# A change to a kernel

A Trainium2 kernel in raw Bass. Each change is traced through the code before it is run; then its result is given, and at the end why.

## The inputs

From the reference program:

~~~python
kernel_name = 'mk_sandwich_d1_jaxref_r8_66b27e'
_drawn_inputs = setup_inputs
def setup_inputs(seed: int=0):
    np.random.seed(seed)
    _w = jnp.asarray
    def _L0_attn_setup():
        import jax, jax.numpy as jnp
        import numpy as np
        H = 16
        HD = 64
        W = 128
        G = 32
        EPS = 1e-06
        NEG = -1e+30
        key = jax.random.key(seed)
        ks = jax.random.split(key, 7)
        B, S, D = (1, 1024, 128)
        inner = H * HD
        s = 0.02
        return {'x': jax.random.normal(ks[0], (B, S, D), jnp.float32), 'norm_w': jnp.ones((D,), jnp.float32), 'w_q': jax.random.normal(ks[1], (D, inner), jnp.float32) * s, 'w_k': jax.random.normal(ks[2], (D, inner), jnp.float32) * s, 'w_v': jax.random.normal(ks[3], (D, inner), jnp.float32) * s, 'w_out': jax.random.normal(ks[4], (inner, D), jnp.float32) * s, 'scorer_w': jax.random.normal(ks[5], (D, 1), jnp.float32) * s, 'scorer_b': jnp.zeros((1,), jnp.float32)}
    _L0_attn_in = _L0_attn_setup()
    def _L0_ffn_setup():
        import jax, jax.numpy as jnp
        import numpy as np
        NUM_EXPERTS = 8
        CAPACITY = 80
        key = jax.random.key(seed)
        ks = jax.random.split(key, 5)
        D, E, F = (128, NUM_EXPERTS, 512)
        inputs = jax.random.normal(ks[0], (2, 256, D), dtype=jnp.float32)
        gate_w = jax.random.normal(ks[1], (D, E), dtype=jnp.float32) * 0.02
        gate_b = jnp.zeros((E,), dtype=jnp.float32)
        w1 = jax.random.normal(ks[2], (E, D, F), dtype=jnp.float32) * 0.02
        b1 = jnp.zeros((E, F), dtype=jnp.float32)
        w2 = jax.random.normal(ks[3], (E, F, D), dtype=jnp.float32) * 0.02
        b2 = jnp.zeros((E, D), dtype=jnp.float32)
        return {'inputs': inputs, 'gate_w': gate_w, 'gate_b': gate_b, 'w1': w1, 'b1': b1, 'w2': w2, 'b2': b2}
    _L0_ffn_in = _L0_ffn_setup()
    _d = {'L0_attn_x': _L0_attn_in['x'], 'L0_attn_norm_w': _L0_attn_in['norm_w'], 'L0_attn_w_q': _L0_attn_in['w_q'], 'L0_attn_w_k': _L0_attn_in['w_k'], 'L0_attn_w_v': _L0_attn_in['w_v'], 'L0_attn_w_out': _L0_attn_in['w_out'], 'L0_attn_scorer_w': _L0_attn_in['scorer_w'], 'L0_attn_scorer_b': _L0_attn_in['scorer_b'], 'L0_ffn_gate_w': _L0_ffn_in['gate_w'], 'L0_ffn_gate_b': _L0_ffn_in['gate_b'], 'L0_ffn_w1': _L0_ffn_in['w1'], 'L0_ffn_b1': _L0_ffn_in['b1'], 'L0_ffn_w2': _L0_ffn_in['w2'], 'L0_ffn_b2': _L0_ffn_in['b2']}
    _x0 = _d['L0_attn_x']
    _d['L0_attn_x'] = jax.random.normal(jax.random.fold_in(jax.random.key(seed), 1), (1, 2048, 128), dtype=_x0.dtype)
    del _x0
    return _d
def setup_inputs(seed=0):
    import zlib
    import numpy as np
    out = dict(_drawn_inputs(seed))
    spreads = {'L0_attn_norm_w': (1.0, 0.2),
     'L0_ffn_gate_b': (0.0, 0.1),
     'L0_ffn_b1': (0.0, 0.1),
     'L0_ffn_b2': (0.0, 0.1)}
    factors = {'L0_attn_w_q': 3.087, 'L0_attn_w_k': 3.775}
    for name, (base, spread) in spreads.items():
        noise = np.random.default_rng([zlib.crc32(name.encode()), seed]).standard_normal(out[name].shape)
        drawn = base * np.exp(spread * noise) if base else spread * noise
        out[name] = jnp.asarray(drawn.astype(out[name].dtype))
    for name, factor in factors.items():
        out[name] = (out[name] * factor).astype(out[name].dtype)
    return out
~~~

## The kernel

This version passes the check below. Parts that the changes do not touch are left out, as marked.

~~~python
from contextlib import ExitStack
import concourse.bass as bass
from concourse import mybir
def build(nc, x, norm_w, w_q, w_k, w_v, w_out, scorer_w, scorer_b, gate_w, gate_b, w1, b1, w2, b2, out):
    f32, f16, u32 = mybir.dt.float32, mybir.dt.float16, mybir.dt.uint32
    ALU, ACT, AX = mybir.AluOpType, mybir.ActivationFunctionType, mybir.AxisListType
    RED = bass.bass_isa.ReduceOp
    P = 128
    S, D = x.shape[1], x.shape[2]
    INNER = w_q.shape[1]
    HD = 64
    H = INNER // HD
    NW = S // P
    G = 32
    K1 = P + G
    CH = INNER // P
    GRP = 4
    NG = H // GRP
    E, F = w1.shape[0], w1.shape[2]
    CAP = 80
    SLOTS = E * CAP
    FC = F // P
    NEG = -2e38
    RMS_EPS, LN_EPS = 1e-6, 1e-5
    WS = 16.0
    EXPONENT = 0x7F800000
    ctx = ExitStack()
    with ctx:
        def sb(name, shape, dt=f32):
            return ctx.enter_context(nc.sbuf_tensor(name, shape, dt))
        def sem(name):
            return ctx.enter_context(nc.semaphore(name))
        X = sb("X", [P, NW, D])
# ... lines 34 to 44 stand in the diff
        w1_sb, w2_sb = sb("w1_sb", [P, E, F]), sb("w2_sb", [P, E, FC, D])
        W1H, W1L = (t[:].rearrange("p (e f) -> p e f", f=F) for t in (WPH, WPL))
        b1r, b1c, b2b = sb("b1r", [E * FC, P]), sb("b1c", [P, E * FC]), sb("b2b", [P, E, D])
        ident = sb("ident", [P, P])
# ... lines 49 to 55 left out
        mhalf = sb("mhalf", [P, NW])
        half_of = sb("half_of", [P, 2])
        zero_row = sb("zero_row", [1, D])
        epscol = sb("epscol", [P, 1])
        idle_p, idle_q, idle_v, idle_w = (sb(n, [P, 1]) for n in ("idle_p", "idle_q", "idle_v", "idle_w"))
# ... lines 61 to 69 stand in the diff
        gteq = sb("gteq", [P, NW, 2])
        gteq16, gtex16 = sb("gteq16", [P, NW, 2], f16), sb("gtex16", [P, NW, 2], f16)
        PAD = 64
        pfa, pfb = sb("pfa", [P, PAD + NW * E]), sb("pfb", [P, PAD + NW * E])
        tot16, ngt, need = sb("tot16", [P, 1], f16), sb("ngt", [P, 1]), sb("need", [P, 1])
        keq, kslot, gslot = (sb(n, [P, NW]) for n in ("keq", "kslot", "gslot"))
        OH = sb("OH", [P, NW, G], f16)
# ... lines 77 to 86 stand in the diff
        SM, PR = sb("SM", [P, 2, GRP, K1]), sb("PR", [P, 2, GRP, K1])
        SM_flat = SM[:].rearrange("p a h k -> p (a h k)")
        tall = SM_flat[:, 0:NW * G]
        OHN = SM_flat[:, NW * G:2 * NW * G].rearrange("p (w g) -> p w g", g=G)
        mn, ssum, rinv = (sb(n, [P, 2, GRP]) for n in ("mn", "ssum", "rinv"))
# ... lines 92 to 95 left out
        OTH, OTL = sb("OTH", [P, CH, P], f16), sb("OTL", [P, CH, P], f16)
        R = sb("R", [P, D])
        ra = sb("ra", [P, D])
        X1 = sb("X1", [P, NW, D])
        s1, m1, v1, r1 = sb("s1", [P, 6]), sb("m1", [P, 2]), sb("v1", [P, 1]), sb("r1", [P, 1])
# ... lines 101 to 113 left out
        Y = X
        OUT = XN
        ps = [ctx.enter_context(nc.psum_tensor(f"ps{i}", [P, 512], f32)) for i in range(8)]
        SB_, PJ = [ps[0], ps[1]], [ps[2], ps[3]]
# ... lines 118 to 123 stand in the diff
        (ld_small, ld_w, ld_moe, top_out, top_in, zrow_out, eo_out, gathered, s_out) = map(
            sem, ("ld_small", "ld_w", "ld_moe", "top_out", "top_in", "zrow_out", "eo_out", "gathered", "s_out"))
        (c_pool, c_wmax, c_wred, c_wsc, c_wh, c_wl, c_stat, c_rstd, c_g, c_gh, c_gl, c_gt, c_gth, c_gtl) = map(
# ... lines 127 to 141 stand in the diff
         disp_done, dt_hi, dt_lo, h_done, h_act, h_sum, e_done, eo_sb, idx_ready, w1_hi, w1_lo, fin_var, fin_rstd,
         fin_mul, fin_add) = map(
            sem, ("t_ready", "tl_ready", "th_ready", "tt_done", "tt_sb", "lg_done", "m_ready", "lm_ready",
                  "le_ready", "mcum", "sec_ready", "disp_done", "dt_hi", "dt_lo", "h_done", "h_act", "h_sum", "e_done",
                  "eo_sb", "idx_ready", "w1_hi", "w1_lo", "fin_var", "fin_rstd", "fin_mul", "fin_add"))
# ... lines 147 to 160 stand in the diff
        def place(seq, name, w):
            if isinstance(w, int):
                return seq.index((w, name))
            per = seq.index((2, name)) - seq.index((1, name))
            assert all(seq.index((i, name)) == seq.index((1, name)) + per * (i - 1) for i in range(1, NW - 1))
            return w * per + (seq.index((1, name)) - per)
        def unit_no(name, w):
            return place(order, name, w)
        def unit_bank(name, w):
            return PJ[order.index((w if isinstance(w, int) else 2, name)) % 2]
        def wait_split(eng, name, w):
            if name[0] == "v":
                eng.wait_ge(unit_hi, place(order, name, w) + 1)
            else:
                eng.wait_ge(unit_lo, place(order_lo, name, w) + 1)
# ... lines 176 to 184 left out
        with nc.Block() as block:
            @block.sync
            def _(sp):
                for i in range(NW // XL):
                    sp.dma_start(X[:, i * XL:(i + 1) * XL, :], x_v[:, i * XL:(i + 1) * XL, :]).then_inc(ld_x[i], 16)
                for i, w in enumerate((w_q, w_k, w_v)):
                    sp.dma_start(WF[i], w).then_inc(ld_w, 16)
                sp.dma_start(WF[3].rearrange("p (c d) -> p c d", d=D),
                             w_out.rearrange("(c p) d -> p c d", p=P)).then_inc(ld_w, 16)
# ... lines 194 to 210 left out
            def _(pool):
# ... lines 212 to 243 left out
                for i in range(2):
                    pool.wait_ge(c_stat, i + 1)
                    dst = (rstd, rms)[i]
# ... lines 247 to 272 stand in the diff
                    pool.wait_ge(eps_added, n)
                    g.tensor_tensor(r[:], vt[:], mhalf[:, 0:1], ALU.pow).then_inc(ln_rstd, 1)
                def split_v(half, unit, readers, splits_before):
                    v_s = slice(half * 512, (half + 1) * 512)
                    pool.wait_ge(unit_hi, unit + 1)
                    if readers is not None:
                        pool.wait_ge(pv_done, readers)
                        pool.wait_ge(v_split, splits_before)
                    g.tensor_tensor(idle_q[:], mhalf[:, 0:1], mhalf[:, 0:1], ALU.add)
                    g.tensor_scalar(VH[:, v_s], VF[:, v_s], 1.0, None, ALU.mult).then_inc(v_head, 1)
# ... lines 283 to 312 stand in the diff
                    body(w)
                body(NW - 1, last=True)
                ln_pow(2 * NW - 1, m1, v1, r1)
                add_x(NW)
                ln_pow(2 * NW, m2, v2, r2)
                for i in range(4):
# ... lines 319 to 321 left out
                    g.tensor_tensor(TL[:, q, :], T[:, q, :], TH[:, q, :], ALU.subtract).then_inc(tl_ready, 1)
# ... lines 323 to 329 left out
                for i in range(NW // XL):
                    c = slice(i * XL, (i + 1) * XL)
                    pool.wait_ge(fin_var, i + 1)
                    g.tensor_tensor(rstd[:, c], vtmp[:, c], mhalf[:, c], ALU.pow).then_inc(fin_rstd, 1)
            @block.scalar
            def _(act):
                a_ = nc.scalar
                act.dma_start(nwcol[:], norm_w.rearrange("(p a) -> p a", a=1)).then_inc(ld_small, 16)
# ... lines 338 to 347 left out
                act.dma_start(b2b[:], b2.rearrange("(a e) d -> a (e d)", a=1).partition_broadcast(P)
                              .rearrange("p a (e d) -> p (a e) d", e=E)).then_inc(ld_small, 16)
                act.wait_ge(c_g, 1)
# ... lines 351 to 360 stand in the diff
                def dest(name):
# ... lines 362 to 368 stand in the diff
                act.wait_ge(c_vg, 1)
                for half in range(2):
                    for i in range(GRP):
                        src = PT if half == 0 else OB
# ... lines 373 to 375 left out
                last.then_inc(c_vgh, 1)
                def exps(w, j):
                    act.wait_ge(scores_read, w * 4 + (j + 1))
                    if not at_start(w, j):
                        act.wait_ge(rinv_ready, w * 4 + (j - 1))
                        act.wait_ge(pg_ready, w * 4 + (j - 1))
                        act.wait_ge(pt_done, w * 4 + (j - 1))
                    p = j % 2
                    for i in range(GRP):
                        last = a_.activation(PR[:, p, i, :], SM[:, p, i, :], ACT.Exp, bias=mn[:, p, i:i + 1], scale=-1.0,
                                             accum_out=ssum[:, p, i:i + 1])
                    last.then_inc(exp_done, 1)
                def body(w, first=False):
                    for j in range(NG):
# ... lines 390 to 393 left out
                        if not at_start(w, j):
                            act.wait_ge(pv_done, w * 4 + (j - 1))
                        act.wait_ge(pt_done, w * 4 + (j + 1))
                        a_.activation(PTH[:, p].rearrange("p h n -> p (h n)"), PTB[p][:], ACT.Copy).then_inc(pt_hi, 1)
                        act.wait_ge(ptg_done, w * 4 + (j + 1))
                        a_.activation(PGH[:, p], PTG[:, 0:P], ACT.Copy).then_inc(ptg_hi, 1)
                        for name in units(w, j):
                            if name == "v1" and not first:
# ... lines 402 to 413 stand in the diff
                with act.Fori(1, NW - 1) as w:
                    body(w)
                body(NW - 1)
                head_of(unit_no("oT1", NW), dest("oT1"), unit_bank("oT1", NW))
                act.wait_ge(t_ready, NW)
                for i in range(4):
                    q = slice(i * NW // 4, (i + 1) * NW // 4)
                    a_.activation(TH[:, q, :], T[:, q, :], ACT.Copy).then_inc(th_ready, 1)
                for i in range(4):
                    act.wait_ge(tt_done, i + 1)
# ... lines 424 to 430 stand in the diff
                a_.activation(DTH[:, 0:512], ps[0][:], ACT.Copy).then_inc(dt_hi, 1)
                a_.activation(DTH[:, 512:SLOTS], ps[1][:, 0:SLOTS - 512], ACT.Copy).then_inc(dt_hi, 1)
                for e in range(E):
# ... lines 434 to 437 left out
            def _(dve):
                v = nc.vector
                chain = [0]
                def link(ins):
                    chain[0] += 1
                    ins.then_inc(dve_chain, 1)
                    dve.wait_ge(dve_chain, chain[0])
# ... lines 445 to 452 left out
                v.tensor_scalar(vtmp[:], mv[:, :, 1], LN_EPS, None, ALU.add).then_inc(c_stat, 1)
# ... lines 454 to 456 left out
                v.tensor_scalar(vtmp[:], rms[:], RMS_EPS, None, ALU.add).then_inc(c_stat, 1)
# ... lines 458 to 461 left out
                dve.wait_ge(c_rstd, 2)
                for w in range(NW):
                    last = v.tensor_scalar(GF[:, w, :], XN[:, w, :], rms[:, w:w + 1], None, ALU.mult)
# ... lines 465 to 504 stand in the diff
                    link(v.max(t16[:, 8 * r:8 * r + 8], srow[:]))
                    if r < G // 8 - 1:
                        link(v.match_replace(srow[:], t16[:, 8 * r:8 * r + 8], srow[:], -3e38))
                dve.sem_inc(c_t16, 1)
                def rest_of(unit, dst, hi, bank):
                    dve.wait_ge(unit_hi, unit + 1)
                    v.tensor_tensor(dst, bank[:], hi, ALU.subtract).then_inc(unit_lo, 1)
# ... lines 512 to 521 stand in the diff
                    if r < G // 8 - 1:
                        link(v.match_replace(tall[:], tmax[:], tall[:], -3e38))
                v.tensor_scalar(gteq[:, :, 0], scol[:], tmax[:, 7:8], None, ALU.is_gt)
# ... lines 525 to 539 left out
                v.tensor_copy(gtex16[:].rearrange("p w e -> p (w e)"), pf[:, PAD - 2:PAD + 2 * NW - 2]).then_inc(c_sel, 1)
                dve.wait_ge(c_cum, 1)
# ... lines 542 to 552 left out
                dve.sem_inc(c_oh, 1)
                link(v.tensor_tensor(OHN[:], OH[:], ntok[:].unsqueeze(2).broadcast_to([P, NW, G]), ALU.mult))
                link(v.tensor_reduce(gi_c[:], OHN[:].rearrange("p w g -> p g w"), AX.X, ALU.add))
                v.tensor_copy(gi_s[:], gi_c[:]).then_inc(c_gi, 1)
                dve.wait_ge(c_gir, 1)
                link(v.tensor_copy(gi_c[:], MISC[:, 256:256 + G]))
                link(v.tensor_tensor(GM[:], gi_c[:].unsqueeze(1).broadcast_to([P, NW, G]),
                                     ntok[:].unsqueeze(2).broadcast_to([P, NW, G]), ALU.is_gt))
                link(v.tensor_scalar(GM[:], GM[:], NEG, None, ALU.mult))
# ... lines 562 to 571 stand in the diff
                        src = PT if half == 0 else OB
                        dst = (slice(i * G, (i + 1) * G), slice(half * 2, half * 2 + 2), slice(i * HD, (i + 1) * HD))
                        last = v.tensor_tensor(
# ... lines 575 to 580 stand in the diff
                    if j == 0:
                        if not (isinstance(w, int) and w == 0):
                            dve.wait_ge(scores_read, w * 4)
                        v.tensor_copy(mask[:, P:K1], GM[:, w, :]).then_inc(mask_set, 1)
                        dve.wait_ge(mask_set, w + 1)
                    dve.wait_ge(scores_done, w * 8 + (2 * j + 2))
                    if not at_start(w, j):
                        dve.wait_ge(exp_done, w * 4 + (j - 1))
# ... lines 589 to 597 stand in the diff
                    dve.wait_ge(exp_done, w * 4 + (j + 1))
                    if not (isinstance(w, int) and w == 0 and j == 0):
                        dve.wait_ge(ptg_done, w * 4 + j)
                    v.tensor_copy(PG[:], PR[:, p, :, P:K1]).then_inc(pg_ready, 1)
                def invert(w, j):
# ... lines 603 to 605 left out
                    v.reciprocal(rinv[:, p, :], ssum[:, p, :]).then_inc(rinv_ready, 1)
                def take_o(w, j):
                    p = j % 2
                    dve.wait_ge(pv_done, w * 4 + (j + 1))
                    dve.wait_ge(rinv_ready, w * 4 + (j + 1))
                    if j == 0 and not (isinstance(w, int) and w == 0):
                        dve.wait_ge(unit_done, unit_no("oT0", w - 1) + 1)
                    if j == 2 and not (isinstance(w, int) and w == 0):
                        dve.wait_ge(unit_done, unit_no("oT1", w) + 1)
                    v.tensor_tensor(OS[:, j * GRP * HD:(j + 1) * GRP * HD].rearrange("p (h d) -> p h d", d=HD),
                                    OB[:, 0:GRP * HD].rearrange("p (h d) -> p h d", d=HD),
                                    rinv[:, p, :].unsqueeze(2).broadcast_to([P, GRP, HD]), ALU.mult).then_inc(o_ready, 1)
# ... lines 618 to 691 left out
                v.tensor_tensor(Lm[:], L[:], lmax_b, ALU.subtract).then_inc(lm_ready, 1)
# ... lines 693 to 714 left out
                link(v.tensor_scalar(gix[:], kept[:], -float(SLOTS + 1), float(SLOTS + 1), ALU.mult, ALU.add))
                link(v.tensor_tensor(gix[:], gix[:], slotv[:], ALU.add))
                v.tensor_copy(gidx[:], gix[:]).then_inc(idx_ready, 1)
                for i in range(4):
# ... lines 719 to 725 stand in the diff
                dve.wait_ge(dt_hi, 2)
                v.tensor_tensor(DTL[:, 512:SLOTS], ps[1][:, 0:SLOTS - 512], DTH[:, 512:SLOTS], ALU.subtract).then_inc(dt_lo, 1)
                def bias_out(e):
                    dve.wait_ge(e_done, e + 1)
                    v.tensor_tensor(EO[:, e, :], ps[6 + e % 2][0:CAP, 0:D], b2b[0:CAP, e, :], ALU.add).then_inc(eo_sb, 1)
                for e in range(E):
# ... lines 732 to 734 left out
                    v.scalar_tensor_tensor(HA[:, e % 2, :].rearrange("p (c s) -> p c s", s=CAP),
                                           ps[2 + e % 4][:, 0:FC * CAP].rearrange("p (c s) -> p c s", s=CAP), ch[:],
                                           b1c[:, e * FC:(e + 1) * FC].unsqueeze(2).broadcast_to([P, FC, CAP]),
                                           ALU.mult, ALU.add).then_inc(h_sum, 1)
# ... lines 739 to 754 left out
                for i in range(NW // XL):
# ... lines 756 to 762 left out
                    v.tensor_tensor(OUT[:, c, :], Y[:, c, :], X1[:, c, :], ALU.add).then_inc(fin_add, 1)
            @block.tensor
            def _(pe):
                mm, tr = nc.tensor.matmul, nc.tensor.transpose
                def three(dst, lh, ll, rh, rl, start, stop):
                    mm(dst, lh, rh, start=start, stop=False)
# ... lines 769 to 774 stand in the diff
                        pe.wait_ge(c_gtl, i - 1)
                    for k in range(4):
                        last = tr(PJ[i % 2][:, k * P:(k + 1) * P], GF[:, 4 * i + k, :], ident[:])
                    last.then_inc(c_gt, 1)
# ... lines 779 to 796 stand in the diff
                        wait_bank(pe, name, -1)
                    weight_unit(name, 0, PJ[i % 2])
                pe.wait_ge(c_sel, 1)
                mm(MISC[:, 128:128 + 2 * NW], upper[:], gteq16[:].rearrange("p w e -> p (w e)"), start=True, stop=False)
                mm(MISC[:, 128:128 + 2 * NW], ones[:], gtex16[:].rearrange("p w e -> p (w e)"), start=False, stop=True)
                mm(MISC[:, 192:193], ones[:], tot16[:], start=True, stop=True).then_inc(c_cum, 1)
                pe.wait_ge(c_gi, 1)
                mm(MISC[:, 256:256 + G], ones[:], gi_s[:], start=True, stop=True).then_inc(c_gir, 1)
                pe.wait_ge(c_gl, 1)
                for part, src in ((0, GH), (G, GL)):
                    for w in range(NW):
# ... lines 808 to 838 stand in the diff
                    if not at_start(w, j):
                        pe.wait_ge(pt_lo, w * 4 + (j - 1))
                    for i in range(GRP):
                        last = tr(PTB[p][:, i * P:(i + 1) * P], PR[:, p, i, 0:P], ident[:])
                    last.then_inc(pt_done, 1)
                    pe.wait_ge(pg_ready, w * 4 + (j + 1))
                    if not (isinstance(w, int) and w == 0 and j == 0):
                        pe.wait_ge(ptg_lo, w * 4 + j)
                    tr(PTG[:, 0:P], PG[:].rearrange("p h g -> p (h g)"), ident[:]).then_inc(ptg_done, 1)
                def values(w, j):
# ... lines 849 to 854 left out
                    pe.wait_ge(ptg_lo, w * 4 + (j + 1))
                    pe.wait_ge(pt_lo, w * 4 + (j + 1))
# ... lines 857 to 862 left out
                    last.then_inc(pv_done, 1)
                def turn_o(name, w):
                    half = int(name[-1])
                    pe.wait_ge(o_ready, w * 4 + 2 if half == 0 else w * 4)
# ... lines 867 to 869 left out
                    last.then_inc(unit_done, 1)
                def project(w):
                    wait_split(pe, "oT1", w)
# ... lines 873 to 879 stand in the diff
                        n = later(w, j, 2)
                        if n:
                            scores(*n, w if j >= 2 else (w - 1))
# ... lines 883 to 905 left out
                wait_bank(pe, "oT1", NW)
# ... lines 907 to 973 left out
~~~

## The check

Each version is built for the chip and then run in the instruction-level simulator with its race detector on. The run must end, and the outputs must be finite and agree with the reference within bounds. A version can fail by a data race, a semaphore race, a deadlock, NaN or inf, wrong values, a read of memory that it has not written, or a refusal by the build. The simulator fills memory that was never written with NaN and refuses most reads of bytes that still belong to an earlier tile.

## Change 1, to the kernel above

~~~diff
--- before.py
+++ after.py
@@ -34,11 +34,13 @@
         XN = sb("XN", [P, NW, D])
         GF = sb("GF", [P, NW, D])
         GH, GL = sb("GH", [P, NW, D], f16), sb("GL", [P, NW, D], f16)
-        GTH, GTL = sb("GTH", [P, S], f16), sb("GTL", [P, S], f16)
+        GTH, GTL = sb("GTH", [P, NW, K1], f16), sb("GTL", [P, NW, K1], f16)
         WB = sb("WB", [P, 5 * INNER])
         WF = [WB[:, i * INNER:(i + 1) * INNER] for i in range(4)]
         WPH, WPL = sb("WPH", [P, 4 * INNER], f16), sb("WPL", [P, 4 * INNER], f16)
-        WH, WL = ([t[:, i * INNER:(i + 1) * INNER] for i in range(4)] for t in (WPH, WPL))
+        MH, ML = (t[:, 0:H * P].rearrange("p (h n) -> p h n", n=P) for t in (WPH, WPL))
+        WVH, WVL = (t[:, 2 * INNER:3 * INNER] for t in (WPH, WPL))
+        WOH, WOL = (t[:, 3 * INNER:4 * INNER] for t in (WPH, WPL))
         nwcol, nwrow, swrow = sb("nwcol", [P, 1]), sb("nwrow", [P, D]), sb("swrow", [P, D])
         sbcol, nwabs = sb("sbcol", [P, 1]), sb("nwabs", [P, 1])
         gw_sb, gb_sb = sb("gw_sb", [P, E]), sb("gb_sb", [P, E])
@@ -61,9 +63,11 @@
         st6 = sb("st6", [P, NW, 6])
         mv = sb("mv", [P, NW, 2])
         vtmp, rstd, rms = sb("vtmp", [P, NW]), sb("rstd", [P, NW]), sb("rms", [P, NW])
-        wmax = sb("wmax", [P, 5])
-        wred, wpow, winv, wsc = (sb(n, [P, 5]) for n in ("wred", "wpow", "winv", "wsc"))
-        cexp, cneg, cy, ch = (sb(n, [P, 1]) for n in ("cexp", "cneg", "cy", "ch"))
+        NS = 2 + H
+        wmax, wred, wpow, winv, wsc = (sb(n, [P, NS]) for n in ("wmax", "wred", "wpow", "winv", "wsc"))
+        cneg = sb("cneg", [P, H])
+        cy, ch = sb("cy", [P, 1]), sb("ch", [P, 1])
+        w1max, w1red, w1pow, w1sc = (sb(n, [P, 1]) for n in ("w1max", "w1red", "w1pow", "w1sc"))
         scol = sb("scol", [P, NW])
         srow, t16 = sb("srow", [NW, P]), sb("t16", [NW, G])
         tmax = sb("tmax", [P, 8])
@@ -77,10 +81,8 @@
         gi_s, gi_c = sb("gi_s", [P, G], f16), sb("gi_c", [P, G])
         GM = sb("GM", [P, NW, G])
         HGH, HGL = sb("HGH", [P, 4, G], f16), sb("HGL", [P, 4, G], f16)
-        QH, QL = sb("QH", [P, CH, P], f16), sb("QL", [P, CH, P], f16)
-        KNH, KNL = sb("KNH", [P, CH, P], f16), sb("KNL", [P, CH, P], f16)
-        KGH, KGL = sb("KGH", [P, CH, G], f16), sb("KGL", [P, CH, G], f16)
-        KPH, KPL = sb("KPH", [P, CH, 2, K1], f16), sb("KPL", [P, CH, 2, K1], f16)
+        AH, AL = sb("AH", [P, H, P], f16), sb("AL", [P, H, P], f16)
+        WQT, WKT = (t[:].rearrange("p h n -> p (h n)").bitcast(f32) for t in (AH, AL))
         VF = sb("VF", [P, INNER])
         VH, VL = sb("VH", [P, INNER], f16), sb("VL", [P, INNER], f16)
         VGH, VGL = sb("VGH", [P, NG, GRP * HD], f16), sb("VGL", [P, NG, GRP * HD], f16)
@@ -118,6 +120,12 @@
         PTG, OB, MISC = ps[5], ps[6], ps[7]
         PT, PTB = ps[4], [ps[4], ps[7]]
         YB = OB[:, GRP * HD:GRP * HD + D]
+        MB = [ps[0], ps[1], ps[4], ps[5]]
+        def product_at(h):
+            return h % 2 * (H // 2) + h // 2
+        def product(h):
+            i = product_at(h)
+            return MB[i // 4][:, (i % 4) * P:(i % 4 + 1) * P]
         top_dram = nc.dram_tensor("top_scratch", [NW, G], f32, kind="Internal").ap()
         eo_dram = nc.dram_tensor("expert_scratch", [SLOTS + 1, D], f32, kind="Internal").ap()
         ld_x = [sem(f"ld_x{i}") for i in range(4)]
@@ -127,15 +135,15 @@
             sem, ("c_pool", "c_wmax", "c_wred", "c_wsc", "c_wh", "c_wl", "c_stat", "c_rstd", "c_g", "c_gh", "c_gl",
                   "c_gt", "c_gth", "c_gtl"))
         dve_chain, pool_chain, act_chain = sem("dve_chain"), sem("pool_chain"), sem("act_chain")
-        (c_scol, c_srow, c_t16, c_sel, c_cum, c_ngt, c_tot, c_oh, c_hg, c_hgs, c_gi, c_gir, c_kg, c_kgs, c_kgp,
-         c_vg, c_vgh, c_vgl, c_b1) = map(
+        (c_scol, c_srow, c_t16, c_sel, c_cum, c_ngt, c_tot, c_oh, c_hg, c_hgs, c_gi, c_gir, c_gk, c_wt, c_wts,
+         c_mm, c_w1max, c_w1red, c_vg, c_vgh, c_vgl, c_b1) = map(
             sem, ("c_scol", "c_srow", "c_t16", "c_sel", "c_cum", "c_ngt", "c_tot", "c_oh", "c_hg", "c_hgs", "c_gi",
-                  "c_gir", "c_kg", "c_kgs", "c_kgp", "c_vg", "c_vgh", "c_vgl", "c_b1"))
-        (scores_done, scores_read, exp_done, rinv_ready, unit_done, unit_hi, unit_lo, k_padded,
+                  "c_gir", "c_gk", "c_wt", "c_wts", "c_mm", "c_w1max", "c_w1red", "c_vg", "c_vgh", "c_vgl", "c_b1"))
+        (scores_done, scores_read, exp_done, rinv_ready, unit_done, unit_hi, unit_lo,
          pt_done, pt_hi, pt_lo, ptg_done, ptg_hi, ptg_lo, pv_done, o_ready, y_done, y_read, var_ready, eps_added,
          ln_rstd, ln_step, mask_set, pg_ready, v_head, v_split, ra_ready, x1_ready) = map(
             sem, ("scores_done", "scores_read", "exp_done", "rinv_ready", "unit_done", "unit_hi",
-                  "unit_lo", "k_padded", "pt_done", "pt_hi", "pt_lo", "ptg_done", "ptg_hi", "ptg_lo", "pv_done",
+                  "unit_lo", "pt_done", "pt_hi", "pt_lo", "ptg_done", "ptg_hi", "ptg_lo", "pv_done",
                   "o_ready", "y_done", "y_read", "var_ready", "eps_added", "ln_rstd", "ln_step", "mask_set", "pg_ready",
                   "v_head", "v_split", "ra_ready", "x1_ready"))
         (t_ready, tl_ready, th_ready, tt_done, tt_sb, lg_done, m_ready, lm_ready, le_ready, mcum, sec_ready,
@@ -147,14 +155,14 @@
         x_v = x[0].rearrange("(w p) d -> p w d", p=P)
         out_v = out[0].rearrange("(w p) d -> p w d", p=P)
         XL = 4
-        FIRST = ["k0", "q0", "k1", "q1", "v0"]
-        STEP = [["k0", "q0"], ["v1", "oT1"], ["k1", "q1"], ["v0", "oT0"]]
+        FIRST = ["a0", "a1", "a2", "a3", "v0"]
+        STEP = [["a0", "v1"], ["a1", "oT1"], ["a2", "v0"], ["a3", "oT0"]]
         def units(w, j):
             if not isinstance(w, int):
                 return STEP[j]
             if w == NW:
                 return ["oT1"] if j == 0 else []
-            none = ["oT1"] if w == 0 else ["k0", "q0", "k1", "q1", "v0"] if w == NW - 1 else []
+            none = ["oT1"] if w == 0 else FIRST if w == NW - 1 else []
             return [u for u in STEP[j] if u not in none]
         order = [(-1, u) for u in FIRST] + [(w, u) for w in range(NW + 1) for j in range(NG) for u in units(w, j)]
         order_lo = [x for x in order if x[1][0] != "v"]
@@ -247,26 +255,6 @@
                     g.tensor_tensor(dst[:], vtmp[:], mhalf[:], ALU.pow).then_inc(c_rstd, 1)
                 pool.wait_ge(c_wmax, 1)
                 g.partition_all_reduce(wred[:], wmax[:], P, RED.max).then_inc(c_wred, 1)
-                pool.wait_ge(c_kgs, 1)
-                for src, dst in ((KGH, KPH), (KGL, KPL)):
-                    for a in range(2):
-                        last = g.tensor_scalar(dst[:, :, a, P:K1], src[:], half_of[:, a:a + 1], 1.0, ALU.mult, ALU.mult)
-                last.then_inc(c_kgp, 1)
-                def pad_keys(half, part):
-                    c = slice(half * CH // 2, (half + 1) * CH // 2)
-                    src, dst = ((KNH, KPH), (KNL, KPL))[part]
-                    for a in range(2):
-                        last = g.tensor_scalar(dst[:, c, a, 0:P], src[:, c, :], half_of[:, a:a + 1], 1.0, ALU.mult, ALU.mult)
-                    if part == 1:
-                        last.then_inc(k_padded, 1)
-                def keys_ready(half, hi_count, lo_count, scores_count, pads_before):
-                    pool.wait_ge(unit_hi, hi_count)
-                    pool.wait_ge(unit_lo, lo_count)
-                    if scores_count is not None:
-                        pool.wait_ge(scores_done, scores_count)
-                    if pads_before is not None:
-                        pool.wait_ge(k_padded, pads_before)
-                    g.tensor_tensor(idle_p[:], mhalf[:, 0:1], mhalf[:, 0:1], ALU.add)
                 def ln_pow(n, var, vt, r):
                     pool.wait_ge(var_ready, n)
                     g.tensor_tensor(vt[:], var[:, 1:2], epscol[:], ALU.add).then_inc(eps_added, 1)
@@ -283,30 +271,18 @@
                     pool.wait_ge(v_head, splits_before + 1)
                     g.tensor_tensor(VL[:, v_s], VF[:, v_s], VH[:, v_s], ALU.subtract).then_inc(v_split, 1)
                 def body(w, first=False, last=False):
-                    if not last:
-                        keys_ready(0, unit_no("k0", w) + 1, place(order_lo, "k0", w) + 1, w * 8 + 4, w * 2 + 2)
-                        pad_keys(0, 0)
-                        pad_keys(0, 1)
                     split_v(1, unit_no("v1", w), None if first else w * 4, w * 2 + 1)
                     if not last:
-                        keys_ready(1, unit_no("k1", w) + 1, place(order_lo, "k1", w) + 1, w * 8 + 8, w * 2 + 3)
+                        split_v(0, unit_no("v0", w), w * 4 + 2, w * 2 + 2)
                     if not first:
                         ln_pow(w * 2 - 1, m1, v1, r1)
-                    if not last:
-                        pad_keys(1, 0)
-                    if not first:
                         add_x(w)
                         ln_pow(w * 2, m2, v2, r2)
-                    if not last:
-                        pad_keys(1, 1)
-                        split_v(0, unit_no("v0", w), w * 4 + 2, w * 2 + 2)
                 def add_x(w):
                     pool.wait_ge(ra_ready, w)
                     g.tensor_tensor(X1[:, w - 1, :], ra[:], X[:, w - 1, :], ALU.add).then_inc(x1_ready, 1)
-                for half in range(2):
-                    keys_ready(half, 2 * half + 1, 2 * half + 1, None, half or None)
-                    pad_keys(half, 0)
-                    pad_keys(half, 1)
+                pool.wait_ge(c_w1max, 1)
+                g.partition_all_reduce(w1red[:], w1max[:], P, RED.max).then_inc(c_w1red, 1)
                 split_v(0, 4, None, 0)
                 body(0, first=True)
                 with pool.Fori(1, NW - 1) as w:
@@ -351,10 +327,14 @@
                 a_.activation(GH[:], GF[:], ACT.Copy).then_inc(c_gh, 1)
                 for i in range(4):
                     act.wait_ge(c_gt, i + 1)
-                    a_.activation(GTH[:, i * 512:(i + 1) * 512], PJ[i % 2][:], ACT.Copy).then_inc(c_gth, 1)
+                    a_.activation(GTH[:, 4 * i:4 * i + 4, 0:P], PJ[i % 2][:].rearrange("p (w n) -> p w n", n=P),
+                                  ACT.Copy).then_inc(c_gth, 1)
                 act.wait_ge(c_wsc, 1)
-                for i in range(4):
-                    a_.activation(WH[i], WF[i], ACT.Copy, scale=wsc[:, i:i + 1]).then_inc(c_wh, 1)
+                for h in range(H):
+                    a_.activation(MH[:, h, :], product(h), ACT.Copy,
+                                  scale=wsc[:, 2 + product_at(h):3 + product_at(h)]).then_inc(c_wh, 1)
+                a_.activation(WVH, WF[2], ACT.Copy, scale=wsc[:, 0:1]).then_inc(c_wh, 1)
+                a_.activation(WOH, WF[3], ACT.Copy, scale=wsc[:, 1:2]).then_inc(c_wh, 1)
                 def head_of(unit, dst, bank):
                     act.wait_ge(unit_done, unit + 1)
                     a_.activation(dst, bank[:], ACT.Copy).then_inc(unit_hi, 1)
@@ -362,7 +342,7 @@
                     half = int(name[-1])
                     if name[0] == "v":
                         return VF[:, half * 512:(half + 1) * 512]
-                    t = {"q": QH, "k": KNH, "o": OTH}[name[0]]
+                    t = {"a": AH, "o": OTH}[name[0]]
                     return t[:, half * 4:(half + 1) * 4, :].rearrange("p c n -> p (c n)")
                 for i, name in enumerate(FIRST):
                     head_of(i, dest(name), PJ[i % 2])
@@ -402,12 +382,8 @@
                                 act.wait_ge(v_split, w * 2)
                             if name == "v0":
                                 act.wait_ge(v_split, w * 2 + 1)
-                            if name in ("q0", "k0"):
-                                act.wait_ge(scores_done, w * 8 + 4)
-                                act.wait_ge(k_padded, w * 2 + 1)
-                            if name in ("q1", "k1"):
-                                act.wait_ge(scores_done, w * 8 + 8)
-                                act.wait_ge(k_padded, w * 2 + 2)
+                            if name[0] == "a":
+                                act.wait_ge(scores_done, w * 8 + (2 * int(name[-1]) + 2))
                             head_of(unit_no(name, w), dest(name), unit_bank(name, w))
                 exps(0, 0)
                 body(0, first=True)
@@ -424,7 +400,7 @@
                     a_.activation(TT[:, i * 512:(i + 1) * 512], ps[i][:], ACT.Copy).then_inc(tt_sb, 1)
                 for i in range(4):
                     a_.activation(W1H[:, 2 * i:2 * i + 2, :], w1_sb[:, 2 * i:2 * i + 2, :], ACT.Copy,
-                                  scale=wsc[:, 4:5]).then_inc(w1_hi, 1)
+                                  scale=w1sc[:]).then_inc(w1_hi, 1)
                 act.wait_ge(lm_ready, 1)
                 a_.activation(L2[:], Lm[:], ACT.Exp).then_inc(le_ready, 1)
                 act.wait_ge(disp_done, 1)
@@ -465,40 +441,48 @@
                 last.then_inc(c_g, 1)
                 dve.wait_ge(c_g, 1)
                 dve.wait_ge(ld_small, 16 * 8)
-                link(v.tensor_tensor(nwrow[:], nwrow[:], swrow[:], ALU.mult))
+                link(v.tensor_tensor(swrow[:], nwrow[:], swrow[:], ALU.mult))
                 for w in range(NW):
-                    last = v.tensor_tensor_reduce(out=X1[:, w, :], in0=GF[:, w, :], in1=nwrow[:], scale=1.0, scalar=0.0,
+                    last = v.tensor_tensor_reduce(out=X1[:, w, :], in0=GF[:, w, :], in1=swrow[:], scale=1.0, scalar=0.0,
                                                   op0=ALU.mult, op1=ALU.add, accum_out=scol[:, w:w + 1])
                 link(last)
                 v.tensor_scalar(scol[:], scol[:], sbcol[:], None, ALU.add).then_inc(c_scol, 1)
-                dve.wait_ge(ld_w, 64)
-                dve.wait_ge(ld_moe, 32)
-                for i in range(4):
-                    v.tensor_reduce(wmax[:, i:i + 1], WF[i], AX.X, ALU.max, apply_absolute_value=True)
-                link(v.tensor_reduce(wmax[:, 4:5], w1_sb[:], AX.XY, ALU.max, apply_absolute_value=True))
+                for i in range(4):
+                    dve.wait_ge(c_wt, i + 1)
+                    v.tensor_tensor((WQT, WKT)[i // 2][:, (i % 2) * 512:(i % 2 + 1) * 512].rearrange("p (c n) -> p c n", n=P),
+                                    MB[i][:].rearrange("p (c n) -> p c n", n=P),
+                                    nwrow[:].unsqueeze(1).broadcast_to([P, 4, P]), ALU.mult).then_inc(c_wts, 1)
+                v.tensor_reduce(wmax[:, 1:2], WF[3], AX.X, ALU.max, apply_absolute_value=True)
+                link(v.tensor_reduce(wmax[:, 0:1], WF[2], AX.X, ALU.max, apply_absolute_value=True))
                 link(v.tensor_reduce(nwabs[:], nwcol[:], AX.X, ALU.max, apply_absolute_value=True))
-                v.tensor_scalar(wmax[:, 0:3], wmax[:, 0:3], nwabs[:], None, ALU.mult).then_inc(c_wmax, 1)
+                v.tensor_scalar(wmax[:, 0:1], wmax[:, 0:1], nwabs[:], None, ALU.mult)
+                for n, i in enumerate((0, 2, 1, 3)):
+                    dve.wait_ge(c_mm, n + 1)
+                    last = v.tensor_reduce(wmax[:, 2 + 4 * i:6 + 4 * i], MB[i][:].rearrange("p (h n) -> p h n", n=P),
+                                           AX.X, ALU.max, apply_absolute_value=True)
+                last.then_inc(c_wmax, 1)
                 dve.wait_ge(c_gh, 1)
                 v.tensor_tensor(GL[:], GF[:], GH[:], ALU.subtract).then_inc(c_gl, 1)
                 for i in range(4):
                     dve.wait_ge(c_gth, i + 1)
-                    v.tensor_tensor(GTL[:, i * 512:(i + 1) * 512], PJ[i % 2][:], GTH[:, i * 512:(i + 1) * 512],
-                                    ALU.subtract).then_inc(c_gtl, 1)
+                    v.tensor_tensor(GTL[:, 4 * i:4 * i + 4, 0:P], PJ[i % 2][:].rearrange("p (w n) -> p w n", n=P),
+                                    GTH[:, 4 * i:4 * i + 4, 0:P], ALU.subtract).then_inc(c_gtl, 1)
                 dve.wait_ge(c_wred, 1)
                 link(v.tensor_scalar(wred[:], wred[:], 1e-30, None, ALU.max))
                 link(v.tensor_scalar(wpow[:].bitcast(u32), wred[:].bitcast(u32), EXPONENT, None, ALU.bitwise_and))
                 link(v.reciprocal(winv[:], wpow[:]))
                 link(v.tensor_scalar(wsc[:], winv[:], WS, None, ALU.mult))
-                link(v.tensor_scalar(wsc[:, 0:3], wsc[:, 0:3], nwcol[:], None, ALU.mult))
-                link(v.tensor_tensor(cexp[:], wpow[:, 0:1], wpow[:, 1:2], ALU.mult))
-                v.tensor_scalar(cneg[:], cexp[:], -(HD ** -0.5) / WS ** 2, None, ALU.mult)
-                link(v.tensor_tensor(cy[:], wpow[:, 2:3], wpow[:, 3:4], ALU.mult))
-                v.tensor_scalar(cy[:], cy[:], 1 / WS ** 2, None, ALU.mult)
-                v.tensor_scalar(ch[:], wpow[:, 4:5], 1 / WS, None, ALU.mult).then_inc(c_wsc, 1)
-                for i in range(4):
-                    dve.wait_ge(c_wh, i + 1)
-                    v.scalar_tensor_tensor(WL[i], WF[i], wsc[:, i:i + 1], WH[i], ALU.mult, ALU.subtract
-                                           ).then_inc(c_wl, 1)
+                link(v.tensor_scalar(wsc[:, 0:1], wsc[:, 0:1], nwcol[:], None, ALU.mult))
+                v.tensor_scalar(cneg[:], wpow[:, 2:NS], -(HD ** -0.5) / WS, None, ALU.mult)
+                link(v.tensor_tensor(cy[:], wpow[:, 0:1], wpow[:, 1:2], ALU.mult))
+                v.tensor_scalar(cy[:], cy[:], 1 / WS ** 2, None, ALU.mult).then_inc(c_wsc, 1)
+                for h in range(H):
+                    dve.wait_ge(c_wh, h + 1)
+                    v.scalar_tensor_tensor(ML[:, h, :], product(h), wsc[:, 2 + product_at(h):3 + product_at(h)],
+                                           MH[:, h, :], ALU.mult, ALU.subtract).then_inc(c_wl, 1)
+                for i, (src, hi, lo) in enumerate(((WF[2], WVH, WVL), (WF[3], WOH, WOL))):
+                    dve.wait_ge(c_wh, H + 1 + i)
+                    v.scalar_tensor_tensor(lo, src, wsc[:, i:i + 1], hi, ALU.mult, ALU.subtract).then_inc(c_wl, 1)
                 dve.wait_ge(c_srow, 1)
                 link(v.tensor_copy(srow[:], MISC[0:NW, 0:P]))
                 for r in range(G // 8):
@@ -512,10 +496,12 @@
                 def parts(name):
                     half = int(name[-1])
                     return [t[:, half * 4:(half + 1) * 4, :].rearrange("p c n -> p (c n)") for t in
-                            {"q": (QL, QH), "k": (KNL, KNH), "o": (OTL, OTH)}[name[0]]]
+                            {"a": (AL, AH), "o": (OTL, OTH)}[name[0]]]
                 for i, name in enumerate(FIRST):
                     if name[0] != "v":
                         rest_of(i, *parts(name), PJ[i % 2])
+                dve.wait_ge(ld_moe, 32)
+                v.tensor_reduce(w1max[:], w1_sb[:], AX.XY, ALU.max, apply_absolute_value=True).then_inc(c_w1max, 1)
                 dve.wait_ge(top_in, 16)
                 for r in range(G // 8):
                     link(v.max(tmax[:], tall[:]))
@@ -562,10 +548,9 @@
                 dve.wait_ge(c_hg, 1)
                 v.tensor_copy(HGH[:], PT[:, 0:G].unsqueeze(1).broadcast_to([P, 4, G]))
                 v.tensor_copy(HGL[:], PT[:, G:2 * G].unsqueeze(1).broadcast_to([P, 4, G])).then_inc(c_hgs, 1)
-                dve.wait_ge(c_kg, 1)
-                kg = PTG[:, 0:CH * G].rearrange("p (c g) -> p c g", g=G)
-                link(v.tensor_copy(KGH[:], kg))
-                v.tensor_tensor(KGL[:], kg, KGH[:], ALU.subtract).then_inc(c_kgs, 1)
+                for part, dst in ((0, GTH), (G, GTL)):
+                    last = v.tensor_copy(dst[:, :, P:K1], PT[:, part:part + G].unsqueeze(1).broadcast_to([P, NW, G]))
+                last.then_inc(c_gk, 1)
                 dve.wait_ge(c_vgh, 1)
                 for half in range(2):
                     for i in range(GRP):
@@ -575,6 +560,12 @@
                             VGL[dst], src[i * G:(i + 1) * G, :].rearrange("p (j i d) -> p j i d", j=2, i=GRP)[:, :, i, :],
                             VGH[dst], ALU.subtract)
                 last.then_inc(c_vgl, 1)
+                dve.wait_ge(c_w1red, 1)
+                link(v.tensor_scalar(w1red[:], w1red[:], 1e-30, None, ALU.max))
+                link(v.tensor_scalar(w1pow[:].bitcast(u32), w1red[:].bitcast(u32), EXPONENT, None, ALU.bitwise_and))
+                link(v.reciprocal(w1sc[:], w1pow[:]))
+                link(v.tensor_scalar(w1sc[:], w1sc[:], WS, None, ALU.mult))
+                v.tensor_scalar(ch[:], w1pow[:], 1 / WS, None, ALU.mult)
                 dve.wait_ge(c_b1, 1)
                 v.tensor_copy(b1c[:], MISC[:, 448:448 + E * FC]).then_inc(y_read, 1)
                 def maxima(w, j):
@@ -589,9 +580,10 @@
                     v.memset(idle_v[:], 0.0)
                     p = j % 2
                     for i in range(GRP):
+                        c = product_at(GRP * j + i)
                         last = v.tensor_tensor_reduce(
                             out=SM[:, p, i, :], in0=SB_[i // 2][:, (i % 2) * K1:(i % 2 + 1) * K1], in1=mask[:],
-                            scale=cneg[:], scalar=3e38, op0=ALU.add, op1=ALU.min, accum_out=mn[:, p, i:i + 1])
+                            scale=cneg[:, c:c + 1], scalar=3e38, op0=ALU.add, op1=ALU.min, accum_out=mn[:, p, i:i + 1])
                     last.then_inc(scores_read, 1)
                 def take_pg(w, j):
                     p = j % 2
@@ -719,7 +711,7 @@
                     dve.wait_ge(w1_hi, i + 1)
                     e = slice(2 * i, 2 * i + 2)
                     v.scalar_tensor_tensor(W1L[:, e].rearrange("p e f -> p (e f)"), w1_sb[:, e].rearrange("p e f -> p (e f)"),
-                                           wsc[:, 4:5], W1H[:, e].rearrange("p e f -> p (e f)"), ALU.mult, ALU.subtract
+                                           w1sc[:], W1H[:, e].rearrange("p e f -> p (e f)"), ALU.mult, ALU.subtract
                                            ).then_inc(w1_lo, 1)
                 dve.wait_ge(dt_hi, 1)
                 v.tensor_tensor(DTL[:, 0:512], ps[0][:], DTH[:, 0:512], ALU.subtract).then_inc(dt_lo, 1)
@@ -769,6 +761,18 @@
                     mm(dst, lh, rl, start=False, stop=False)
                     return mm(dst, ll, rh, start=False, stop=stop)
                 pe.wait_ge(c_pool, 1)
+                pe.wait_ge(ld_w, 64)
+                for i in range(4):
+                    for k in range(4):
+                        c = (i % 2) * 4 + k
+                        last = tr(MB[i][:, k * P:(k + 1) * P], WF[i // 2][:, c * P:(c + 1) * P], ident[:])
+                    last.then_inc(c_wt, 1)
+                pe.wait_ge(c_wts, 4)
+                for h in range(H):
+                    rows, cols = slice((h % 2) * HD, (h % 2 + 1) * HD), slice(h // 2 * P, (h // 2 + 1) * P)
+                    last = mm(product(h), WQT[rows, cols], WKT[rows, cols], start=True, stop=True)
+                    if h % 8 >= 6:
+                        last.then_inc(c_mm, 1)
                 pe.wait_ge(c_g, 1)
                 for i in range(4):
                     if i >= 2:
@@ -779,18 +783,17 @@
                 pe.wait_ge(c_scol, 1)
                 tr(MISC[0:NW, 0:P], scol[:], ident[:]).then_inc(c_srow, 1)
                 def weight_unit(name, w, bank):
-                    half = int(name[-1])
-                    gh, gl = GTH[:, bass.ts(w, P)], GTL[:, bass.ts(w, P)]
+                    k = int(name[-1])
+                    gh, gl = GTH[:, w, 0:P], GTL[:, w, 0:P]
                     if name[0] == "v":
-                        f = slice(half * 512, (half + 1) * 512)
-                        last = three(bank[:], gh, gl, WH[2][:, f], WL[2][:, f], True, True)
+                        f = slice(k * 512, (k + 1) * 512)
+                        last = three(bank[:], gh, gl, WVH[:, f], WVL[:, f], True, True)
                     else:
-                        i = "qk".index(name[0])
                         for c in range(4):
-                            f = slice((half * 4 + c) * P, (half * 4 + c + 1) * P)
-                            last = three(bank[:, c * P:(c + 1) * P], WH[i][:, f], WL[i][:, f], gh, gl, True, True)
+                            h = 4 * k + c
+                            last = three(bank[:, c * P:(c + 1) * P], MH[:, h, :], ML[:, h, :], gh, gl, True, True)
                     last.then_inc(unit_done, 1)
-                pe.wait_ge(c_wl, 3)
+                pe.wait_ge(c_wl, H + 1)
                 pe.wait_ge(c_gtl, 4)
                 for i, name in enumerate(FIRST):
                     if i >= 2:
@@ -808,31 +811,26 @@
                         last = mm(PT[:, part:part + G], src[:, w, :], OH[:, w, :], start=(w == 0), stop=(w == NW - 1))
                 last.then_inc(c_hg, 1)
                 pe.wait_ge(c_hgs, 1)
-                for c in range(CH):
-                    f = slice(c * P, (c + 1) * P)
-                    last = three(PTG[:, c * G:(c + 1) * G], WH[1][:, f], WL[1][:, f], HGH[:, 0, :], HGL[:, 0, :], True, True)
-                last.then_inc(c_kg, 1)
                 hgh, hgl = (t[:].rearrange("p a g -> p (a g)") for t in (HGH, HGL))
                 for half, bank in enumerate((PT, OB)):
                     f = slice(half * 512, (half + 1) * 512)
-                    last = three(bank[:], hgh, hgl, WH[2][:, f], WL[2][:, f], True, True)
+                    last = three(bank[:], hgh, hgl, WVH[:, f], WVL[:, f], True, True)
                 last.then_inc(c_vg, 1)
                 pe.wait_ge(ld_small, 16 * 8)
                 tr(MISC[:, 448:448 + E * FC], b1r[:], ident[0:E * FC, 0:E * FC]).then_inc(c_b1, 1)
-                pe.wait_ge(c_kgp, 1)
+                pe.wait_ge(c_gk, 1)
                 pe.wait_ge(c_vgl, 1)
-                pe.wait_ge(c_wl, 4)
+                pe.wait_ge(c_wl, H + 2)
                 def scores(w, j, made):
-                    if j in (0, 2):
-                        half = j // 2
-                        pe.wait_ge(k_padded, w * 2 + (half + 1))
-                        wait_split(pe, f"q{half}", made)
+                    wait_split(pe, f"a{j}", made)
                     if not (isinstance(w, int) and w == 0 and j == 0):
                         pe.wait_ge(scores_read, w * 4 + j)
                     for a in range(2):
-                        c = 2 * j + a
-                        three(SB_[a][:, 0:2 * K1], QH[:, c, :], QL[:, c, :], KPH[:, c].rearrange("p a k -> p (a k)"),
-                              KPL[:, c].rearrange("p a k -> p (a k)"), True, True).then_inc(scores_done, 1)
+                        for b in range(2):
+                            h = GRP * j + 2 * a + b
+                            last = three(SB_[a][:, b * K1:(b + 1) * K1], AH[:, h, :], AL[:, h, :], GTH[:, w, :], GTL[:, w, :],
+                                         True, True)
+                        last.then_inc(scores_done, 1)
                 def turn_probs(w, j):
                     p = j % 2
                     pe.wait_ge(exp_done, w * 4 + (j + 1))
@@ -873,7 +871,7 @@
                     pe.wait_ge(o_ready, w * 4 + 1 if not isinstance(w, int) or w < NW else w * 4)
                     for c in range(CH):
                         f = slice(c * D, (c + 1) * D)
-                        last = three(YB, OTH[:, c, :], OTL[:, c, :], WH[3][:, f], WL[3][:, f], c == 0, c == CH - 1)
+                        last = three(YB, OTH[:, c, :], OTL[:, c, :], WOH[:, f], WOL[:, f], c == 0, c == CH - 1)
                     last.then_inc(y_done, 1)
                 def body(w, first=False):
                     for j in range(NG):
~~~

### Trace

1. Hunks, in order.
- Buffers: GTH/GTL grow to [P, NW, K1] f16; WH/WL are replaced by MH/ML, WVH/WVL and WOH/WOL over WPH/WPL.
- Scales: wmax, wred, wpow, winv, wsc become [P, 18]; cneg becomes [P, H]; w1max, w1red, w1pow, w1sc are new; cexp goes.
- Q and key buffers become AH/AL [P, H, P] f16, with f32 views WQT/WKT.
- MB = ps0, ps1, ps4, ps5 and product_at are new.
- Semaphores: c_kg, c_kgs, c_kgp, k_padded go; c_gk, c_wt, c_wts, c_mm, c_w1max, c_w1red come.
- Unit lists: a0..a3 replace q and k.
- Pool: key padding goes; the w1 reduction comes.
- ACT: GTH is strided, MH is read from PSUM, and the unit waits are on scores_done.
- DVE: swrow product, WQT/WKT, maxima over MB, ML, gathered columns of GTH/GTL from PT, w1 scale, per-head cneg.
- PE: weight transposes, products, new units and scores, no gathered-key matmuls, WOH/WOL in the projection.

2. Space. Removed per partition: 4 × 2048 for QH, QL, KNH, KNL, 1024 for KGH/KGL, 10240 for KPH/KPL, 19456 bytes in all. Added: 8192 for AH/AL, 2048 for GTH/GTL growth, and a few hundred bytes of scales. The total falls by about 9 KB.

3. Do the aliased views lose data? WQT on AH is 16 × 128 × 2 = 4096 bytes = 1024 f32, the right size. The products read WQT/WKT on PE. AH is first overwritten by ACT in `head_of(0, ...)` behind `act.wait_ge(unit_done, unit + 1)`, an increment of a PE matmul later than the products. The Trainium skill's TensorEngine page says matmuls complete in program order, so the reads are over. AL is written by DVE after `unit_hi`, later still. This alias is ordered.

4. Weight transposes and products. DVE takes MB[i] after `dve.wait_ge(c_wt, i + 1)`: i = 0, 1 fill WQT columns 0..1023, i = 2, 3 WKT. nwrow stays norm_w because the scorer product now lands in swrow, behind the ld_small wait. PE overwrites MB only after `pe.wait_ge(c_wts, 4)`. product_at: h = 0 → 0 (ps0), 1 → 8 (ps4), 6 → 3 (ps0), 7 → 11 (ps4), 14 → 7 (ps1), 15 → 15 (ps5). c_mm therefore marks banks in the order MB 0, 2, 1, 3, which is exactly `enumerate((0, 2, 1, 3))`. Odd heads use rows 64..127 and even heads rows 0..63; they write different banks, so row tiles never share one. All 18 wmax columns are written.

5. Start-up cycle? PE waits for ld_w, then c_wts, which DVE gives after c_scol with nothing owed by PE. DVE then waits c_mm, which PE supplies. GTL release `c_gtl` for i >= 2 comes from DVE after ACT's c_gth; ACT needs c_gt 1 and 2, already issued. Pool's c_wred needs only c_wmax. ACT's MH copies need c_wsc, given after GTL. No cycle shows in the printed lines.

6. The MH/ML split. ACT runs h = 0..15 with only `act.wait_ge(c_wsc, 1)` in front. DVE follows with `dve.wait_ge(c_wh, h + 1)` and reads product(h). Can ACT read ps0 for h = 2 while DVE still reads ps0 for h = 0? ACT has no wait on c_wl, so yes: after c_wh = 1 ACT does h = 1 in ps4, then h = 2 in ps0, and DVE may be in h = 0. The Trainium skill's PSUM page says that two engines on one bank and quadrant collide, reads against reads included. This is a conflict of reads, possible by timing; whether the detector counts it is not shown. It stays open as a B candidate.

7. Reuse of product banks. PE waits `c_wl, H + 1` = 17: 16 ML increments plus WVL. Each ML follows its own MH, so both readers of ps0, ps1, ps4, ps5 are done before the later PE writes there. Closed.

8. Gathered columns. PE accumulates hi into PT[:, 0:32] and lo into PT[:, 32:64] (ps4), then `last.then_inc(c_hg, 1)`. DVE now runs four copies from PT:
- `v.tensor_copy(HGH[:], PT[:, 0:G]...)`
- `v.tensor_copy(HGL[:], PT[:, G:2 * G]...).then_inc(c_hgs, 1)`
- two more, `last = v.tensor_copy(dst[:, :, P:K1], PT[:, part:part + G]...)`, for GTH then GTL, and then `last.then_inc(c_gk, 1)`.

So c_hgs is raised after copy 2, with copies 3 and 4 still to read PT. What does PE do at c_hgs = 1? Formerly it wrote PTG (ps5) next, and DVE had no further read of the sums in PT. The removed block leaves `pe.wait_ge(c_hgs, 1)` followed directly by `for half, bank in enumerate((PT, OB))` with `three(bank[:], hgh, hgl, WVH[:, f], WVL[:, f], True, True)`. Half 0 writes all 512 columns of PT, columns 0..63 included.

9. Is there any other order between those? PE's wait on c_gk stands after c_vg and the b1r transpose, beyond the write. DVE waits for nothing between copy 2 and copies 3 and 4. The semaphore c_hgs covers only DVE instructions up to copy 2. Copy 3 produces 16 × 32 = 512 elements per partition, and copy 4 as many, so PE starts its matmul while DVE is reading. GTH's gathered columns may get value projections instead of gathered rows. It is both an unordered write against a read of the same bytes and a same-bank access by two engines.

10. Remaining places. scores(w, j) writes 2 × 160 columns per bank and increments scores_done twice per j, 8 per window. ACT's `w * 8 + (2j + 2)` for a{j} is met once step j's scores of window w are done, so AH is not overwritten early, and AL follows unit_hi. GTH's columns 128..159 are read only after c_gk. cneg[:, c] uses product_at, the column of wpow that scaled the same head. w1max is computed after ld_moe, and w1sc and ch on DVE precede their use; ACT's read of w1sc comes late, after tt_done. These add no fault.

11. Ranking. The read-read overlap of step 6 comes earlier but depends on timing and on whether reads count. Step 8's overlap has no ordering edge at all and is met on every run: PE's write to PT against DVE's reads for GTH/GTL. Wrong values would be a consequence, with the race detector expected to stop first. The forecast is a data race on ps4.

Verdict before the run: it fails with a data race (chance of passing: 4 in 100).

### Result

The version failed with a data race.

~~~text
PsumBankConflict: PSUM bank conflict (core 0): DVE READ(ps0) and the earlier Activation READ(ps0) both use PSUM bank 0, partitions 0-31, and nothing orders them: the earlier instruction is Activation instruction #20 and engine DVE is only synchronized with Activation instructions through #14.
Prior Instruction I-320 : ACT Activation out=[dt.float16@WPH_set+768:[[4096, 128], [1, 128]]] in=[dt.float32@ps0_set+384:[[512, 128], [1, 128]], 0, dt.float32@wsc_set+5:[[18, 128], [1, 1]], 0] func=ActivationFunctionType.Copy  update:S[c_wh]++1
Current Instruction I-791 : DVE TensorScalarPtr wait:S[c_wh]>=1 out=[dt.float16@WPL_set:[[4096, 128], [1, 128]]] in=[dt.float32@ps0_set:[[512, 128], [1, 128]], dt.float32@wsc_set+2:[[18, 128], [1, 1]], dt.float16@WPH_set:[[4096, 128], [1, 128]]] op0=AluOpType.mult reverse0=False op1=AluOpType.subtract reverse1=False apply_transpose=False is_tensor_scalar_addr=False is_scalar_tensor_tensor=True is_tensor_tensor_scan=False negate_second_output=False  update:S[c_wl]++1
~~~

## Trying a fix

Step 6 found it: ACT #20 is h = 6 (`ps0_set+384`), DVE's I-791 is h = 0 (`wsc_set+2`), and `c_wh` 1 covers only #14. DVE must wait for all H copies. Step 8's overlap on PT is mended too: PE waits for `c_gk`.

~~~diff
--- before.py
+++ after.py
@@ -478,5 +478,5 @@
                 v.tensor_scalar(cy[:], cy[:], 1 / WS ** 2, None, ALU.mult).then_inc(c_wsc, 1)
                 for h in range(H):
-                    dve.wait_ge(c_wh, h + 1)
+                    dve.wait_ge(c_wh, H)
                     v.scalar_tensor_tensor(ML[:, h, :], product(h), wsc[:, 2 + product_at(h):3 + product_at(h)],
                                            MH[:, h, :], ALU.mult, ALU.subtract).then_inc(c_wl, 1)
@@ -812,4 +812,5 @@
                 last.then_inc(c_hg, 1)
                 pe.wait_ge(c_hgs, 1)
+                pe.wait_ge(c_gk, 1)
                 hgh, hgl = (t[:].rearrange("p a g -> p (a g)") for t in (HGH, HGL))
                 for half, bank in enumerate((PT, OB)):
~~~

At `c_wh` 16 ACT has read all products, and its next two copies read WF, so DVE has the banks alone. ACT owes those copies only `c_wsc`, so no cycle arises. `c_gk` follows `c_hgs` on DVE with no wait between, so PE cannot stall there. No space is added. The remaining risk is a later hidden fault, such as Pool's new order of splits before `ln_pow`, whose DVE partner lines are left out. Chance of passing: 82 in 100.

The patched version passed the check.

The run confirms that the two waits together pass; it tested neither alone, and the patched version was not run on a chip. The `c_wh` wait cures the reported fault, but with more order than needed: `c_wh` at 7 would free ps0 and at 8 ps4, so ML work there could overlap ACT's copies from ps1 and ps5. The `c_gk` wait closes step 8's overlap by the code. No other place shows in the printed lines.

## Why change 1 failed

The PSUM page sets the rule: two engines must be ordered per bank and quadrant, reads included, so a wait for one head's own copy leaves ACT's later copies from that bank unordered. Before the change the split read WF in SBUF, where no bank rule applies.

For PT, an increment vouches only for reads up to it.

On a chip the PSUM page gives error 1004 and mostly wrong data for colliding ScalarE and VectorE reads; whether these streams overlap in time was not run.

The trace in hindsight. The forecast of a data race was right, but step 11 put it on ps4, while the message names ps0.

Step 6 held the real cause. Step 11 demoted it with "depends on timing and on whether reads count"; reads count on the PSUM page that step 6 cites, and the pair lacks an edge just as step 8's does.

Step 8's second fault stands by the code, though no run reached it. That PE starts while DVE is reading (step 9) and that the overlap is met on every run (step 11) go beyond the code, which shows only that nothing orders the two. The counts recomputed (19456 bytes, 18 columns, c_wl 17) hold.

To carry over. When a hi/lo split moves its source from SBUF to PSUM, check that the two engines' accesses to each bank and quadrant are all ordered, one way or the other; a wait for one slice's own count leaves the first engine's later reads of that bank unordered, and two reads also conflict.
